# A change to a kernel

A Trainium2 kernel in raw Bass. Each change is traced through the code before it is run; then its result is given, and at the end why.

## The inputs

The reference program's inputs, by name, type and shape:

~~~text
x: float32 [8, 128, 256]
ctx_2048: float32 [8, 128, 256]
g_xattn: float32 [1]
g_ffn: float32 [1]
L0_xattn_time_decay: float32 [256]
L0_xattn_time_first: float32 [256]
L0_ffn_gate_w: float32 [16, 256]
L0_ffn_w_gate_up: float32 [16, 256, 352]
L0_ffn_w_down: float32 [16, 176, 256]
L0_ffn_shared_gate_up: float32 [256, 704]
L0_ffn_shared_down: float32 [352, 256]
~~~

## The kernel

This version passes the check below. Parts that the changes do not touch are left out, as marked.

~~~python
from contextlib import ExitStack
import concourse.bass as bass
from concourse import mybir
ALU = mybir.AluOpType
ACT = mybir.ActivationFunctionType
AX = mybir.AxisListType
F32 = mybir.dt.float32
F16 = mybir.dt.float16
BF16 = mybir.dt.bfloat16
U32 = mybir.dt.uint32
I32 = mybir.dt.int32
P = 128
EPS = 1e-5
NEG = -1e38
def gated_wkv_moe(nc, x, ctx_in, g_xattn, g_ffn, decay, first, gate_w, w_gate_up, w_down, s_gate_up, s_down, out):
    NB, T, D = x.shape
    NE, _, J2 = w_gate_up.shape
    J = J2 // 2
    S2 = s_gate_up.shape[1]
    SJ = S2 // 2
    NTOK = NB * T
    DC = D // P
    JH = J // 2
    PAIRS = 2 * NTOK
    NT = PAIRS // P + NE - 1
    NTP = 32
    SEQ = 2 * DC
    TP = T + 1
    NCH = NB // 2
    BESIDE = [[], [], [0, 1, 2], [3, 4, 5]]
    LAST = [6, 7]
    SCH = [(k * P, min(P, SJ - k * P)) for k in range((SJ + P - 1) // P)]
    assert T == P and DC == 2 and NT < NTP and JH <= P and PAIRS <= 2048
    xn_rows = nc.dram_tensor("xn_rows", (NTOK, D), F32, kind="Internal").ap()
    y_rows = nc.dram_tensor("y_rows", (PAIRS + NT * P, D), F32, kind="Internal").ap()
    with ExitStack() as ctx:
        def sb(name, shape, dt=F32):
            return ctx.enter_context(nc.sbuf_tensor(name, shape, dt))
        def psum(name, shape, dt=F32):
            return ctx.enter_context(nc.psum_tensor(name, shape, dt))
        def sem(name):
            return ctx.enter_context(nc.semaphore(name))
# ... lines 43 to 45 left out
        s_dn = sb("s_dn", [P, len(SCH), D])
        gate_rows = sb("gate_rows", [NE, D])
        gate_t = sb("gate_t", [P, DC, NE])
        x1 = sb("x1", [P, NB, D])
# ... lines 50 to 53 left out
        yw, e2v, num, den, diff = wk[:, 0:2], wk[:, 2:4], wk[:, 4], wk[:, 5], wk[:, 6:8]
        y2 = xg[:, 0:2 * NB, :].rearrange("p (b k) d -> p b k d", k=2)
        xn = sb("xn", [P, 4, D])
# ... lines 57 to 73 left out
        tg = sb("tg", [P, 2])
        xnT = sb("xnT", [P, NB, DC, P])
        th = sb("th", [P, 2, SJ])
        hs = sb("hs", [P, 2, SJ])
        hsT = sb("hsT", [P, 2, len(SCH), P])
        lg = sb("lg", [P, NB, NE])
        top = sb("top", [P, NB, 8])
        topi = sb("topi", [P, NB, 8], U32)
        mask = sb("mask", [P, 2, NB, NE], BF16)
        both = sb("both", [P, NB + 1, NE], BF16)
        tiles = sb("tiles", [P, NE])
        ends = sb("ends", [P, NE])
# ... lines 86 to 93 left out
        row_hot = free[:, 0:hot_words].bitcast(F16).rearrange("p (q r) -> p q r", r=P)
        tile_hot = free[:, hot_words:hot_words + tile_words].bitcast(F16).rearrange("p (q i) -> p q i", i=NTP)
        tile_val = free[:, hot_words + tile_words:hot_words + 2 * tile_words].bitcast(F16).rearrange("p (q i) -> p q i", i=NTP)
        at = hot_words + 2 * tile_words
# ... lines 98 to 103 left out
        ended = free[0:1, at:at + NTP * NE].rearrange("p (i e) -> p i e", e=NE)
        at += NTP * NE
        esub = free[:, at:at + NB * NE].rearrange("p (b e) -> p b e", e=NE)
        pad_val = sb("pad_val", [P, NTP])
        pair_u = sb("pair_u", [P, NTP], U32)
        token_u = sb("token_u", [P, NTP], U32)
        owner_f = sb("owner_f", [1, NTP])
        owner = sb("owner", [1, NTP], I32)
# ... lines 112 to 119 left out
        ident = sb("ident", [P, P])
# ... lines 121 to 124 left out
        iota_t = sb("iota_t", [P, NTP])
# ... lines 126 to 128 left out
        pad_row = sb("pad_row", [P, NTP])
        bank_in = psum("bank_in", [P, 2, 512])
        bank_y = psum("bank_y", [P, 512])
        bank_x = psum("bank_x", [P, 512])
        bank_l = psum("bank_l", [P, 512])
# ... lines 134 to 161 left out
        yw_turned = sem("yw_turned")
        x1_ready = sem("x1_ready")
        xn_ready = sem("xn_ready")
        xn_turned = sem("xn_turned")
        xnT_ready = sem("xnT_ready")
        gate_turned = sem("gate_turned")
        gate_ready = sem("gate_ready")
        logits_ready = sem("logits_ready")
        sgu_ready = sem("sgu_ready")
        sth_ready = sem("sth_ready")
        hs_ready = sem("hs_ready")
        hs_turned = sem("hs_turned")
        hsT_ready = sem("hsT_ready")
        sy_ready = sem("sy_ready")
        sy_added = sem("sy_added")
        both_ready = sem("both_ready")
        ranks_ready = sem("ranks_ready")
# ... lines 179 to 181 left out
        owner_ready = sem("owner_ready")
# ... lines 183 to 208 left out
        def _(sp):
            for c in range(NCH):
                sp.dma_start(x1[:, 2 * c:2 * c + 2, :], x_dram[:, 2 * c:2 * c + 2, :]).then_inc(x_in[c], 16)
            sp.dma_start(gate_rows[:], gate_w).then_inc(small_in, 16)
            sp.dma_start(s_gu[:], s_gate_up.rearrange("(c p) j -> p c j", p=P)).then_inc(shared_in, 16)
            for k, (at, n) in enumerate(SCH):
                sp.dma_start(s_dn[0:n, k, :], s_down[at:at + n, :]).then_inc(shared_in, 16)
            for q in range(4):
                sp.dma_start(w_gu[:, 4 * q:4 * q + 4], wgu_dram[:, 4 * q:4 * q + 4]).then_inc(experts_in, 16)
                sp.dma_start(w_dn[:, 4 * q:4 * q + 4], wdn_dram[:, 4 * q:4 * q + 4]).then_inc(experts_in, 16)
            for b in range(NB):
                sp.wait_ge(xn_ready, b + 1)
                sp.dma_start(xn_dram[:, b, :], xn[:, b % 4, :]).then_inc(xn_stored[b % 4], 16)
            sp.wait_ge(rows_scattered[0], 16 * ((NT + 1) // 2))
            sp.wait_ge(rows_scattered[1], 16 * (NT // 2))
# ... lines 224 to 226 left out
            for b in range(NB):
                sp.wait_ge(out_ready, b + 1)
                sp.dma_start(out_dram[:, b, :], x1[:, b, :]).then_inc(out_stored, 16)
            sp.wait_ge(out_stored, 16 * NB)
        @block.gpsimd
        def _(pool):
            steps = [0]
            def do(ins):
                steps[0] += 1
                ins.then_inc(pool_step, 1)
            def settle():
                pool.wait_ge(pool_step, steps[0])
            do(pool.memset(ident[:], 0.0))
# ... lines 240 to 244 left out
            settle()
            def rsqrt(which, c):
                pool.wait_ge(var_ready, NCH * which + c + 1)
                pair = slice(2 * c, 2 * c + 2)
                pool.tensor_tensor(rstd[:, which, pair], vpe[:, pair], neg_half[:, pair],
                                   ALU.pow).then_inc(rstd_ready, 1)
# ... lines 251 to 258 left out
            pool.iota(iota_e[:], pattern=[[1, NE]], base=0, channel_multiplier=0, **kw).then_inc(consts_ready, 1)
            pool.iota(iota_t[:], pattern=[[1, NTP]], base=0, channel_multiplier=0, **kw).then_inc(consts_ready, 1)
            pool.iota(iota_r[:], pattern=[[1, P]], base=0, channel_multiplier=0, **kw).then_inc(consts_ready, 1)
            pool.iota(pair_no[:], pattern=[[NTOK, 2], [P, NB]], base=1, channel_multiplier=1, **kw).then_inc(consts_ready, 1)
            pool.iota(limits[:], pattern=[[P, NB]], base=0, channel_multiplier=0, **kw).then_inc(consts_ready, 1)
            pool.iota(pad_row[:], pattern=[[P, NTP]], base=PAIRS + 1, channel_multiplier=1, **kw).then_inc(consts_ready, 1)
            for c in range(NCH):
                pool.wait_ge(exps_ready, c + 1)
                if c >= 2:
                    pool.wait_ge(yw_ready, c - 1)
                pool.tensor_tensor(e2v[:, c % 2], ex[:, c % 2, 2, :, 1:TP], kv[:, c, 1, :, 1:TP],
                                   ALU.mult).then_inc(e2v_ready, 1)
                rsqrt(1, c)
            def gather(i):
                pool.indirect_dma_start(xg[:, i % 4, :], None, xn_rows,
                                        bass.IndirectOffsetOnAxis(token_u[:, i:i + 1], 0)).then_inc(rows_gathered[i % 4], 16)
            def scatter(i):
                pool.wait_ge(yt_ready, i + 1)
                pool.indirect_dma_start(y_rows, bass.IndirectOffsetOnAxis(pair_u[:, i:i + 1], 0),
                                        yt[:, i % 2, :], None).then_inc(rows_scattered[i % 2], 16)
            pool.wait_ge(indices_ready, 2)
            for q in range(4):
                pool.wait_ge(xn_stored[q], 16 * (NB // 4))
            AHEAD = 4
# ... lines 283 to 291 left out
        def _(act):
# ... lines 293 to 299 left out
            act.wait_ge(small_in, 16 * 5)
            act.activation(tg[:], gates[:], ACT.Tanh).then_inc(gates_ready, 1)
            act.activation(wcol[:], cols[:, 0, :], ACT.Exp).then_inc(gates_ready, 1)
            def norm_in(b):
                act.wait_ge(shift_ready, b // 2 + 1)
                act.activation(kn[:, b, :], x1[:, b, :], ACT.Identity, bias=shift[:, 0, b:b + 1],
                               scale=rstd[:, 0, b:b + 1]).then_inc(kn_ready, 1)
            def move_kv(b):
                c = b // 2
                act.wait_ge(in_turned, b + 1)
                act.activation(kv[:, c, :, DC * (b % 2):DC * (b % 2) + DC, 1:TP],
                               bank_in[:, b % 2, :].rearrange("p (k s t) -> p k s t", k=2, s=DC),
                               ACT.Copy).then_inc(kv_ready, 1)
            def exps(c):
                act.wait_ge(diff_ready, c + 1)
                if c == 0:
                    act.wait_ge(decay_ready, 3)
                if c >= 2:
                    act.wait_ge(yw_ready, c - 1)
                    act.wait_ge(e2v_ready, c - 1)
                e = ex[:, c % 2]
                n = 0
                for k in range(DC):
                    a = diff[:, c % 2, k:SEQ:DC, :]
                    w, u, neg_w, neg_u = wcol[:, k:k + 1], cols[:, 1, k:k + 1], neg_cols[:, 0, k:k + 1], neg_cols[:, 1, k:k + 1]
                    for kind, (scale, bias) in enumerate(((-1.0, u), (-1.0, neg_w), (1.0, neg_u), (1.0, w))):
                        act.activation(e[:, kind, k:SEQ:DC, 1:TP], a, ACT.Relu, bias=bias,
                                       scale=scale).then_inc(relu_done, 1)
                act.wait_ge(relu_done, 4 * DC * (c + 1))
                flat = e[:, :, :, 1:TP].rearrange("p k s t -> p (k s) t")
                act.activation(flat, flat, ACT.Exp, scale=-1.0).then_inc(exps_ready, 1)
            def move_xnT(b):
                act.wait_ge(xn_turned, b + 1)
                act.activation(xnT[:, b], bank_x[:, 0:DC * P].rearrange("p (c t) -> p c t", c=DC),
                               ACT.Copy).then_inc(xnT_ready, 1)
            def shared_tanh(b):
                act.wait_ge(sgu_ready, b + 1)
                if b >= 2:
                    act.wait_ge(hs_ready, b - 1)
                act.activation(th[:, b % 2], sg_banks[b % 2][:, 0, 0:SJ], ACT.Tanh, scale=0.5).then_inc(sth_ready, 1)
            def move_hsT(b):
                act.wait_ge(hs_turned, b + 1)
                if b >= 2:
                    act.wait_ge(sy_ready, b - 1)
                full = SJ // P
                act.activation(hsT[:, b % 2, 0:full, :], bank_h[:, 0:full * P].rearrange("p (k t) -> p k t", t=P),
                               ACT.Copy).then_inc(hsT_ready, 1)
                rest = SCH[full][1]
                act.activation(hsT[0:rest, b % 2, full, :], bank_h[0:rest, full * P:(full + 1) * P],
                               ACT.Copy).then_inc(hsT_ready, 1)
            def move_gate():
                act.wait_ge(gate_turned, 1)
                act.activation(gate_t[:], bank_h[:, 0:DC * NE].rearrange("p (c e) -> p c e", c=DC),
                               ACT.Copy).then_inc(gate_ready, 1)
            norm_in(0)
            norm_in(1)
# ... lines 356 to 367 left out
            move_kv(5)
            norm_in(6)
            norm_in(7)
            move_kv(6)
            move_kv(7)
            for c in range(NCH):
                for n, b in enumerate(BESIDE[c]):
                    if n >= 2:
                        move_hsT(b - 2)
                    shared_tanh(b)
                if BESIDE[c]:
                    move_hsT(BESIDE[c][-2])
                    move_hsT(BESIDE[c][-1])
                if c + 2 < NCH:
                    exps(c + 2)
                move_xnT(2 * c)
                move_xnT(2 * c + 1)
            for b in LAST:
                shared_tanh(b)
            for b in LAST:
                move_hsT(b)
            act.wait_ge(esub_ready, 2)
            act.activation(esub, esub, ACT.Exp).then_inc(eexp_ready, 1)
            act.activation(etop[:], etop[:], ACT.Exp).then_inc(eexp_ready, 1)
            def silu(i, par):
                act.wait_ge(gu_ready, i + 1)
                act.activation(sg[:, par, :], gu_bank[par][:, 0:J], ACT.Silu).then_inc(sg_ready, 1)
            def move_y(i, par, reused):
                act.wait_ge(y_ready, i + 1)
                if reused is not None:
                    act.wait_ge(rows_scattered[par], reused)
                act.activation(yt[:, par, :], yo_bank[par][:, 0:D], ACT.Copy).then_inc(yt_ready, 1)
            for i in range(4):
                silu(i, i % 2)
# ... lines 402 to 411 left out
        def _(pe):
            pe.wait_ge(consts_ready, 1)
            pe.wait_ge(small_in, 16 * 5)
            for k in range(DC):
                mm = pe.transpose(bank_h[:, k * NE:(k + 1) * NE], gate_rows[:, k * P:(k + 1) * P], ident[0:NE, 0:NE])
            mm.then_inc(gate_turned, 1)
            def turn_in(b):
                c = b // 2
                pe.wait_ge(kn_ready, b + 1)
                pe.wait_ge(v_in[c], 16)
                if b >= 2:
                    pe.wait_ge(kv_ready, b - 1)
                for s, rows in enumerate((kn, v_rows)):
                    for k in range(DC):
                        at = (s * DC + k) * P
                        mm = pe.transpose(bank_in[:, b % 2, at:at + P], rows[:, b, k * P:(k + 1) * P], ident[:])
                mm.then_inc(in_turned, 1)
            def turn_yw(b):
                c = b // 2
                pe.wait_ge(yw_ready, c + 1)
                if b >= 1:
                    pe.wait_ge(x1_ready, b)
                for k in range(DC):
                    mm = pe.transpose(bank_y[:, k * P:(k + 1) * P], yw[:, c % 2, DC * (b % 2) + k, :], ident[:])
                mm.then_inc(yw_turned, 1)
            def turn_xn(b):
                pe.wait_ge(xn_ready, b + 1)
                if b >= 1:
                    pe.wait_ge(xnT_ready, b)
                done = sum(x < 2 * NCH and x in sum(BESIDE[:b // 2 + 1], []) for x in range(NB))
                if done:
                    pe.wait_ge(sy_added, done)
                for k in range(DC):
                    mm = pe.transpose(bank_x[:, k * P:(k + 1) * P], xn[:, b % 4, k * P:(k + 1) * P], ident[:])
                mm.then_inc(xn_turned, 1)
            def logits(b):
                pe.wait_ge(xnT_ready, b + 1)
                if b == 0:
                    pe.wait_ge(gate_ready, 1)
                for k in range(DC):
                    mm = pe.matmul(bank_l[:, b * NE:(b + 1) * NE], xnT[:, b, k, :], gate_t[:, k, :],
                                   start=(k == 0), stop=(k == DC - 1))
                mm.then_inc(logits_ready, 1)
            def shared_up(b):
                if b == 0:
                    pe.wait_ge(shared_in, 16 * (1 + len(SCH)))
                if b == 1:
                    pe.wait_ge(kv_ready, NB)
                if b >= 2:
                    pe.wait_ge(hs_ready, b - 1)
                for n in range(2):
                    for k in range(DC):
                        mm = pe.matmul(sg_banks[b % 2][:, n, 0:SJ], xnT[:, b, k, :], s_gu[:, k, n * SJ:(n + 1) * SJ],
                                       start=(k == 0), stop=(k == DC - 1))
                mm.then_inc(sgu_ready, 1)
            def turn_hs(b):
                pe.wait_ge(hs_ready, b + 1)
                if b >= 1:
                    pe.wait_ge(hsT_ready, 2 * b)
                for k, (at, n) in enumerate(SCH):
                    mm = pe.transpose(bank_h[0:n, k * P:(k + 1) * P], hs[:, b % 2, at:at + n], ident[:])
                mm.then_inc(hs_turned, 1)
            def shared_down(b):
                pe.wait_ge(hsT_ready, 2 * b + 2)
                if b >= 1:
                    pe.wait_ge(sy_added, b)
                for k, (at, n) in enumerate(SCH):
                    mm = pe.matmul(bank_x[:, DC * P:DC * P + D], hsT[0:n, b % 2, k, :], s_dn[0:n, k, :],
                                   start=(k == 0), stop=(k == len(SCH) - 1))
                mm.then_inc(sy_ready, 1)
            for b in range(NB):
                turn_in(b)
            for c in range(NCH):
                if BESIDE[c]:
                    b0, b1, b2 = BESIDE[c]
                    shared_up(b0)
                    shared_up(b1)
                    turn_hs(b0)
                    shared_down(b0)
                    turn_hs(b1)
                turn_yw(2 * c)
                turn_yw(2 * c + 1)
                if BESIDE[c]:
                    shared_up(b2)
                    shared_down(b1)
                    turn_hs(b2)
                    shared_down(b2)
                for b in (2 * c, 2 * c + 1):
                    turn_xn(b)
                    logits(b)
            for b in LAST:
                shared_up(b)
            pe.wait_ge(both_ready, 1)
            pe.wait_ge(consts_ready, 11)
            pe.matmul(bank_l[:, 0:(NB + 1) * NE], tri[:], both[:].rearrange("p b e -> p (b e)"), start=True, stop=False)
            for b in range(NB):
                mm = pe.matmul(bank_l[:, (b + 1) * NE:(NB + 1) * NE].rearrange("p (b e) -> p b e", e=NE), ones[:],
                               both[:, b:b + 1, :].to_broadcast([P, NB - b, NE]), start=False, stop=(b == NB - 1))
            mm.then_inc(ranks_ready, 1)
            turn_hs(LAST[0])
            shared_down(LAST[0])
            turn_hs(LAST[1])
            pe.wait_ge(hot_ready, 1)
            for q in range(2 * NB):
                pe.wait_ge(hot_ready, q + 2)
                mm = pe.matmul(bank_y[:, 0:NTP], row_hot[:, q, :], tile_val[:, q, :], start=(q == 0), stop=(q == 2 * NB - 1))
            mm.then_inc(table_ready, 1)
            shared_down(LAST[1])
            def turn_x(i, par, q4, landed):
                pe.wait_ge(rows_gathered[q4], landed)
                for k in range(DC):
                    mm = pe.transpose(t_bank[par][:, k * P:(k + 1) * P], xg[:, q4, k * P:(k + 1) * P], ident[:])
                mm.then_inc(xg_turned, 1)
            def gate_up(i, par, expert):
                pe.wait_ge(xgT_ready, i + 1)
                for k in range(DC):
                    mm = pe.matmul(gu_bank[par][:, 0:J2], xgT[:, par, k, :],
                                   w_gu[:, bass.ds(expert, 1), k, :].rearrange("p a j -> p (a j)"),
                                   start=(k == 0), stop=(k == DC - 1))
                mm.then_inc(gu_ready, 1)
            def turn_h(i, par):
                pe.wait_ge(h_ready, i + 1)
                for k in range(2):
                    mm = pe.transpose(ht_bank[par][0:JH, k * P:(k + 1) * P], h[:, par, k * JH:(k + 1) * JH], ident[:])
                mm.then_inc(h_turned, 1)
            def down(i, par, expert, reused=True):
                pe.wait_ge(hT_ready, i + 1)
                if reused:
                    pe.wait_ge(yt_ready, i - 1)
                for k in range(2):
                    mm = pe.matmul(yo_bank[par][:, 0:D], hT[:, par, k, :],
                                   w_dn[:, bass.ds(expert, 1), k, :].rearrange("p a d -> p (a d)"),
                                   start=(k == 0), stop=(k == 1))
                mm.then_inc(y_ready, 1)
            def owner_of(i):
                return pe.value_load(owner[0:1, bass.ds(i, 1)], min_val=0, max_val=NE - 1)
            def edge(i):
                if i < NT:
                    gate_up(i, i % 2, owner_of(i))
                if 1 <= i <= NT:
                    turn_h(i - 1, (i - 1) % 2)
                if i + 1 < NT:
                    turn_x(i + 1, (i + 1) % 2, (i + 1) % 4, 16 * ((i + 1) // 4 + 1))
                if i >= 2:
                    down(i - 2, i % 2, owner_of(i - 2), reused=(i >= 4))
            pe.wait_ge(owner_ready, 1)
            pe.wait_ge(experts_in, 16 * 8)
            pe.wait_ge(sy_added, NB)
            turn_x(0, 0, 0, 16)
            for i in range(4):
                edge(i)
            ROUNDS = (NT - 4) // 4
# ... lines 564 to 576 left out
        def _(dve):
            steps = [0]
            def do(ins):
                steps[0] += 1
                ins.then_inc(dve_step, 1)
                return steps[0]
            def need(n):
                dve.wait_ge(dve_step, n)
            def settle():
                need(steps[0])
            do(dve.memset(kv[:, :, 0, :, 0:1].rearrange("p c s o -> p c (s o)"), NEG))
            do(dve.memset(decay_t[:], 0.0))
            do(dve.memset(ex[:, :, :, :, 0:1].rearrange("p a k s o -> p (a k) (s o)"), 0.0))
            do(dve.memset(vb[:, :, 0:1], 0.0))
            settle()
            do(dve.memset(decay_t[:, :, 0:1], NEG))
            def variance(which, c):
                a = do(dve.bn_stats(stats[:, 2 * c, :], x1[:, 2 * c, :]))
                if which:
                    add_yw(2 * c + 1)
                b = do(dve.bn_stats(stats[:, 2 * c + 1, :], x1[:, 2 * c + 1, :]))
                need(a)
                do(dve.bn_aggr(mv[:, 2 * c, :], stats[:, 2 * c, :]))
                need(b)
                do(dve.bn_aggr(mv[:, 2 * c + 1, :], stats[:, 2 * c + 1, :]))
                settle()
                dve.tensor_scalar(vpe[:, 2 * c:2 * c + 2], mv[:, 2 * c:2 * c + 2, 1], EPS, None,
                                  ALU.add).then_inc(var_ready, 1)
            def shifts(c):
                dve.wait_ge(rstd_ready, c + 1)
                pair = slice(2 * c, 2 * c + 2)
                dve.scalar_tensor_tensor(shift[:, 0, pair], mv[:, pair, 0], -1.0, rstd[:, 0, pair], ALU.mult,
                                         ALU.mult).then_inc(shift_ready, 1)
            def differences(c):
                dve.wait_ge(kv_ready, 2 * c + 2)
                k_all = kv[:, c, 0].rearrange("p s t -> p (s t)")
                n = do(dve.tensor_tensor_scan(pp[:, c % 2].rearrange("p s t -> p (s t)"),
                                              decay_t[:].rearrange("p s t -> p (s t)"), k_all, NEG, ALU.add, ALU.max))
                yield n
                need(n)
                if c >= 2:
                    dve.wait_ge(relu_done, 4 * DC * (c - 1))
                dve.tensor_tensor(diff[:, c % 2], pp[:, c % 2, :, 0:T], kv[:, c, 0, :, 1:TP],
                                  ALU.subtract).then_inc(diff_ready, 1)
                yield
            def recurrence(c, early, between, after):
                par = c % 2
                e1, e1b, e2, e2b = (ex[:, par, k] for k in range(4))
                v = kv[:, c, 1, :, 1:TP]
                flat = "p s t -> p (s t)"
                dve.wait_ge(exps_ready, c + 1)
                ev = do(dve.tensor_tensor(vb[:, :, 1:TP], e2b[:, :, 1:TP], v, ALU.mult))
                b = do(dve.tensor_tensor_scan(bb[:].rearrange(flat), e1b.rearrange(flat), e2b.rearrange(flat), 0.0,
                                              ALU.mult, ALU.add))
                need(ev)
                a = do(dve.tensor_tensor_scan(aa[:].rearrange(flat), e1b.rearrange(flat), vb[:].rearrange(flat), 0.0,
                                              ALU.mult, ALU.add))
                need(b)
                d = do(dve.tensor_tensor(den, e1[:, :, 1:TP], bb[:, :, 0:T], ALU.mult))
                need(a)
                m = do(dve.tensor_tensor(num, e1[:, :, 1:TP], aa[:, :, 0:T], ALU.mult))
                early()
                need(d)
                d = do(dve.tensor_tensor(den, den, e2[:, :, 1:TP], ALU.add))
                need(m)
                dve.wait_ge(e2v_ready, c + 1)
                m = do(dve.tensor_tensor(num, num, e2v[:, par], ALU.add))
                between()
                need(d)
                d = do(dve.reciprocal(den, den))
                after()
                need(d)
                if c >= 2:
                    dve.wait_ge(yw_turned, 2 * c - 2)
                dve.tensor_tensor(yw[:, par], num, den, ALU.mult).then_inc(yw_ready, 1)
            def add_yw(b):
                dve.wait_ge(yw_turned, b + 1)
                dve.scalar_tensor_tensor(x1[:, b, :], bank_y[:, 0:D], tg[:, 0:1], x1[:, b, :], ALU.mult,
                                         ALU.add).then_inc(x1_ready, 1)
                dve.wait_ge(x1_ready, b + 1)
            def normalise(b):
                if b % 2 == 0:
                    dve.wait_ge(rstd_ready, NCH + b // 2 + 1)
                if b >= 4:
                    dve.wait_ge(xn_stored[b % 4], 16 * (b // 4))
                    dve.wait_ge(xn_turned, b - 3)
                dve.tensor_scalar(xn[:, b % 4, :], x1[:, b, :], mv[:, b, 0:1], rstd[:, 1, b:b + 1],
                                  ALU.subtract, ALU.mult).then_inc(xn_ready, 1)
            def shared_h(b):
                par = b % 2
                dve.wait_ge(sth_ready, b + 1)
                if b >= 2:
                    dve.wait_ge(hs_turned, b - 1)
                do(dve.scalar_tensor_tensor(hs[:, par], th[:, par], 1.0, sg_banks[par][:, 0, 0:SJ], ALU.add, ALU.mult))
                settle()
                dve.scalar_tensor_tensor(hs[:, par], sg_banks[par][:, 1, 0:SJ], 0.5, hs[:, par], ALU.mult,
                                         ALU.mult).then_inc(hs_ready, 1)
            def add_shared(b):
                dve.wait_ge(sy_ready, b + 1)
                dve.scalar_tensor_tensor(x1[:, b, :], bank_x[:, DC * P:DC * P + D], tg[:, 1:2], x1[:, b, :], ALU.mult,
                                         ALU.add).then_inc(sy_added, 1)
            def decays():
                dve.wait_ge(gates_ready, 2)
                do(dve.tensor_copy(neg_cols[:, 0], wcol[:]))
                dve.tensor_scalar(neg_cols[:, 1], cols[:, 1], -1.0, None, ALU.mult).then_inc(decay_ready, 1)
                settle()
                dve.tensor_scalar(wcol[:], wcol[:], -1.0, None, ALU.mult).then_inc(decay_ready, 1)
                dve.wait_ge(decay_ready, 2)
                for k in range(DC):
                    at = decay_t[:, k:SEQ:DC, 1:TP]
                    ins = dve.tensor_scalar(at, at, wcol[:, k:k + 1], None, ALU.add)
                    if k == DC - 1:
                        ins.then_inc(decay_ready, 1)
                    else:
                        do(ins)
            def input_variance(c):
                dve.wait_ge(x_in[c], 16)
                variance(0, c)
# ... lines 695 to 703 left out
            input_variance(3)
            shifts(2)
            for _ in differences(1):
                pass
            shifts(3)
            for c in range(NCH):
                beside = BESIDE[c]
                def shared_first():
                    if beside:
                        shared_h(beside[1])
                def shared_zero():
                    if beside:
                        shared_h(beside[0])
                ahead = differences(c + 2) if c + 2 < NCH else iter(())
                recurrence(c, shared_zero, shared_first, lambda: next(ahead, None))
                next(ahead, None)
                if beside:
                    add_shared(beside[0])
                add_yw(2 * c)
                variance(1, c)
                if beside:
                    add_shared(beside[1])
                    shared_h(beside[2])
                normalise(2 * c)
                normalise(2 * c + 1)
                if beside:
                    add_shared(beside[2])
            dve.wait_ge(logits_ready, NB)
            do(dve.tensor_copy(lg[:].rearrange("p b e -> p (b e)"), bank_l[:, 0:NB * NE]))
            settle()
            for b in range(NB):
                do(dve.max(top[:, b, :], lg[:, b, :]))
            settle()
            for b in range(NB):
                do(dve.max_index(topi[:, b, :], top[:, b, :], lg[:, b, :]))
            settle()
            dve.wait_ge(consts_ready, 11)
            for k in range(2):
                do(dve.tensor_tensor(mask[:, k], iota_e[:].unsqueeze(1).to_broadcast([P, NB, NE]),
                                     topi[:, :, k:k + 1].to_broadcast([P, NB, NE]), ALU.is_equal))
            settle()
            dve.tensor_tensor(both[:, 0:NB, :], mask[:, 0], mask[:, 1], ALU.add).then_inc(both_ready, 1)
            for b in LAST:
                shared_h(b)
# ... lines 748 to 772 left out
            do(dve.tensor_tensor(tile_hot, iota_t[:].unsqueeze(1).to_broadcast([P, 2 * NB, NTP]),
                                 tile_u[:].unsqueeze(2).to_broadcast([P, 2 * NB, NTP]), ALU.is_equal))
            settle()
            dve.tensor_tensor(tile_val, tile_hot, pair_no[:].unsqueeze(2).to_broadcast([P, 2 * NB, NTP]),
                              ALU.mult).then_inc(hot_ready, 1)
            for q in range(2 * NB):
                dve.tensor_scalar(row_hot[:, q, :], iota_r[:], row_f[:, q:q + 1], None,
                                  ALU.is_equal).then_inc(hot_ready, 1)
            do(dve.tensor_tensor(ended, ends[0:1, :].unsqueeze(1).to_broadcast([1, NTP, NE]),
                                 iota_t[0:1, :].unsqueeze(2).to_broadcast([1, NTP, NE]), ALU.is_le))
            settle()
            do(dve.tensor_reduce(owner_f[:], ended, AX.X, ALU.add))
            settle()
            dve.tensor_scalar(owner[:], owner_f[:], float(NE - 1), None, ALU.min).then_inc(owner_ready, 1)
            dve.wait_ge(table_ready, 1)
            do(dve.scalar_tensor_tensor(pad_val[:], bank_y[:, 0:NTP], 0.0, pad_row[:], ALU.is_equal, ALU.mult))
            settle()
            dve.scalar_tensor_tensor(pair_u[:], bank_y[:, 0:NTP], -1.0, pad_val[:], ALU.add,
                                     ALU.add).then_inc(indices_ready, 1)
            dve.wait_ge(indices_ready, 1)
            dve.tensor_single_scalar(token_u[:], pair_u[:], NTOK - 1, ALU.bitwise_and).then_inc(indices_ready, 1)
            add_shared(LAST[0])
            dve.tensor_tensor(esub, lg[:], top[:, :, 0:1].to_broadcast([P, NB, NE]),
                              ALU.subtract).then_inc(esub_ready, 1)
            dve.tensor_tensor(etop[:], top[:, :, 1], top[:, :, 0], ALU.subtract).then_inc(esub_ready, 1)
            add_shared(LAST[1])
            dve.wait_ge(eexp_ready, 2)
            do(dve.tensor_reduce(esum[:], esub, AX.X, ALU.add))
# ... lines 801 to 806 left out
            settle()
            def move_x(i, par):
                dve.wait_ge(xg_turned, i + 1)
                dve.tensor_copy(xgT[:, par].rearrange("p c t -> p (c t)"), t_bank[par][:, 0:DC * P]).then_inc(xgT_ready, 1)
            def gated(i, par):
                dve.wait_ge(sg_ready, i + 1)
                dve.tensor_tensor(h[:, par, :], sg[:, par, :], gu_bank[par][:, J:J2], ALU.mult).then_inc(h_ready, 1)
            def move_h(i, par):
                dve.wait_ge(h_turned, i + 1)
                dve.tensor_copy(hT[:, par].rearrange("p c t -> p (c t)"), ht_bank[par][0:JH, 0:2 * P]).then_inc(hT_ready, 1)
            def edge(i):
                if 1 <= i <= NT:
                    move_h(i - 1, (i - 1) % 2)
                if i + 1 < NT:
                    move_x(i + 1, (i + 1) % 2)
                if i < NT:
                    gated(i, i % 2)
# ... lines 824 to 833 left out
            for b in range(NB):
# ... lines 835 to 838 left out
                dve.scalar_tensor_tensor(x1[:, b, :], y2[:, b, 1, :], wts[:, 1, b:b + 1], x1[:, b, :], ALU.mult,
                                         ALU.add).then_inc(out_ready, 1)
_INS = ['x', 'ctx_2048', 'g_xattn', 'g_ffn', 'L0_xattn_time_decay', 'L0_xattn_time_first', 'L0_ffn_gate_w',
        'L0_ffn_w_gate_up', 'L0_ffn_w_down', 'L0_ffn_shared_gate_up', 'L0_ffn_shared_down']
def kernel(**inputs):
# ... lines 844 to 848 left out
    for name in _INS:
        a = np.ascontiguousarray(inputs[name])
        arrays[f"in_{name}"] = a
        args.append(nc.dram_tensor(f"in_{name}", a.shape, mybir.dt.from_np(a.dtype), kind="ExternalInput").ap())
    out = nc.dram_tensor("out", inputs['x'].shape, F32, kind="ExternalOutput").ap()
# ... lines 854 to 857 left out
~~~

## The check

Each version is built for the chip and then run in the instruction-level simulator with its race detector on. The run must end, and the outputs must be finite and agree with the reference within bounds. A version can fail by a data race, a semaphore race, a deadlock, NaN or inf, wrong values, a read of memory that it has not written, or a refusal by the build. The simulator fills memory that was never written with NaN and refuses most reads of bytes that still belong to an earlier tile.

## Change 1, to the kernel above

~~~diff
--- before.py
+++ after.py
@@ -27,8 +27,7 @@
     SEQ = 2 * DC
     TP = T + 1
     NCH = NB // 2
-    BESIDE = [[], [], [0, 1, 2], [3, 4, 5]]
-    LAST = [6, 7]
+    LAST = [NB - 2, NB - 1]
     SCH = [(k * P, min(P, SJ - k * P)) for k in range((SJ + P - 1) // P)]
     assert T == P and DC == 2 and NT < NTP and JH <= P and PAIRS <= 2048
     xn_rows = nc.dram_tensor("xn_rows", (NTOK, D), F32, kind="Internal").ap()
@@ -167,6 +166,7 @@
         gate_turned = sem("gate_turned")
         gate_ready = sem("gate_ready")
         logits_ready = sem("logits_ready")
+        lg_ready = sem("lg_ready")
         sgu_ready = sem("sgu_ready")
         sth_ready = sem("sth_ready")
         hs_ready = sem("hs_ready")
@@ -328,10 +328,15 @@
                 act.wait_ge(relu_done, 4 * DC * (c + 1))
                 flat = e[:, :, :, 1:TP].rearrange("p k s t -> p (k s) t")
                 act.activation(flat, flat, ACT.Exp, scale=-1.0).then_inc(exps_ready, 1)
-            def move_xnT(b):
-                act.wait_ge(xn_turned, b + 1)
-                act.activation(xnT[:, b], bank_x[:, 0:DC * P].rearrange("p (c t) -> p c t", c=DC),
+            def move_xnT(c):
+                act.wait_ge(xn_turned, c + 1)
+                act.activation(xnT[:, 2 * c:2 * c + 2], bank_x[:].rearrange("p (b c t) -> p b c t", b=2, c=DC),
                                ACT.Copy).then_inc(xnT_ready, 1)
+            def move_logits(c):
+                act.wait_ge(logits_ready, c + 1)
+                act.activation(lg[:, 2 * c:2 * c + 2, :],
+                               bank_l[:, 2 * c * NE:(2 * c + 2) * NE].rearrange("p (b e) -> p b e", e=NE),
+                               ACT.Copy).then_inc(lg_ready, 1)
             def shared_tanh(b):
                 act.wait_ge(sgu_ready, b + 1)
                 if b >= 2:
@@ -371,17 +376,15 @@
             move_kv(6)
             move_kv(7)
             for c in range(NCH):
-                for n, b in enumerate(BESIDE[c]):
-                    if n >= 2:
-                        move_hsT(b - 2)
-                    shared_tanh(b)
-                if BESIDE[c]:
-                    move_hsT(BESIDE[c][-2])
-                    move_hsT(BESIDE[c][-1])
+                if c >= 1:
+                    shared_tanh(2 * c - 2)
+                    shared_tanh(2 * c - 1)
+                    move_hsT(2 * c - 2)
+                    move_hsT(2 * c - 1)
                 if c + 2 < NCH:
                     exps(c + 2)
-                move_xnT(2 * c)
-                move_xnT(2 * c + 1)
+                move_xnT(c)
+                move_logits(c)
             for b in LAST:
                 shared_tanh(b)
             for b in LAST:
@@ -426,31 +429,30 @@
                         at = (s * DC + k) * P
                         mm = pe.transpose(bank_in[:, b % 2, at:at + P], rows[:, b, k * P:(k + 1) * P], ident[:])
                 mm.then_inc(in_turned, 1)
-            def turn_yw(b):
-                c = b // 2
+            def turn_yw(c):
                 pe.wait_ge(yw_ready, c + 1)
-                if b >= 1:
-                    pe.wait_ge(x1_ready, b)
-                for k in range(DC):
-                    mm = pe.transpose(bank_y[:, k * P:(k + 1) * P], yw[:, c % 2, DC * (b % 2) + k, :], ident[:])
+                if c >= 2:
+                    pe.wait_ge(sy_added, 2 * c - 2)
+                for s in range(SEQ):
+                    mm = pe.transpose(bank_y[:, s * P:(s + 1) * P], yw[:, c % 2, s, :], ident[:])
                 mm.then_inc(yw_turned, 1)
-            def turn_xn(b):
-                pe.wait_ge(xn_ready, b + 1)
-                if b >= 1:
-                    pe.wait_ge(xnT_ready, b)
-                done = sum(x < 2 * NCH and x in sum(BESIDE[:b // 2 + 1], []) for x in range(NB))
-                if done:
-                    pe.wait_ge(sy_added, done)
-                for k in range(DC):
-                    mm = pe.transpose(bank_x[:, k * P:(k + 1) * P], xn[:, b % 4, k * P:(k + 1) * P], ident[:])
+            def turn_xn(c):
+                pe.wait_ge(xn_ready, 2 * c + 2)
+                for n in range(2):
+                    for k in range(DC):
+                        at = (DC * n + k) * P
+                        mm = pe.transpose(bank_x[:, at:at + P], xn[:, (2 * c + n) % 4, k * P:(k + 1) * P], ident[:])
                 mm.then_inc(xn_turned, 1)
-            def logits(b):
-                pe.wait_ge(xnT_ready, b + 1)
-                if b == 0:
+            def logits(c):
+                pe.wait_ge(xnT_ready, c + 1)
+                if c == 0:
                     pe.wait_ge(gate_ready, 1)
-                for k in range(DC):
-                    mm = pe.matmul(bank_l[:, b * NE:(b + 1) * NE], xnT[:, b, k, :], gate_t[:, k, :],
-                                   start=(k == 0), stop=(k == DC - 1))
+                else:
+                    pe.wait_ge(lg_ready, c)
+                for b in (2 * c, 2 * c + 1):
+                    for k in range(DC):
+                        mm = pe.matmul(bank_l[:, b * NE:(b + 1) * NE], xnT[:, b, k, :], gate_t[:, k, :],
+                                       start=(k == 0), stop=(k == DC - 1))
                 mm.then_inc(logits_ready, 1)
             def shared_up(b):
                 if b == 0:
@@ -473,32 +475,27 @@
                 mm.then_inc(hs_turned, 1)
             def shared_down(b):
                 pe.wait_ge(hsT_ready, 2 * b + 2)
+                if b < NB - 2:
+                    pe.wait_ge(x1_ready, b // 2 + 2)
                 if b >= 1:
                     pe.wait_ge(sy_added, b)
                 for k, (at, n) in enumerate(SCH):
-                    mm = pe.matmul(bank_x[:, DC * P:DC * P + D], hsT[0:n, b % 2, k, :], s_dn[0:n, k, :],
+                    mm = pe.matmul(bank_y[:, 0:D], hsT[0:n, b % 2, k, :], s_dn[0:n, k, :],
                                    start=(k == 0), stop=(k == len(SCH) - 1))
                 mm.then_inc(sy_ready, 1)
             for b in range(NB):
                 turn_in(b)
             for c in range(NCH):
-                if BESIDE[c]:
-                    b0, b1, b2 = BESIDE[c]
-                    shared_up(b0)
-                    shared_up(b1)
-                    turn_hs(b0)
-                    shared_down(b0)
-                    turn_hs(b1)
-                turn_yw(2 * c)
-                turn_yw(2 * c + 1)
-                if BESIDE[c]:
-                    shared_up(b2)
-                    shared_down(b1)
-                    turn_hs(b2)
-                    shared_down(b2)
-                for b in (2 * c, 2 * c + 1):
-                    turn_xn(b)
-                    logits(b)
+                if c >= 1:
+                    shared_up(2 * c - 2)
+                    shared_up(2 * c - 1)
+                turn_yw(c)
+                if c >= 1:
+                    for b in (2 * c - 2, 2 * c - 1):
+                        turn_hs(b)
+                        shared_down(b)
+                turn_xn(c)
+                logits(c)
             for b in LAST:
                 shared_up(b)
             pe.wait_ge(both_ready, 1)
@@ -514,7 +511,7 @@
             pe.wait_ge(hot_ready, 1)
             for q in range(2 * NB):
                 pe.wait_ge(hot_ready, q + 2)
-                mm = pe.matmul(bank_y[:, 0:NTP], row_hot[:, q, :], tile_val[:, q, :], start=(q == 0), stop=(q == 2 * NB - 1))
+                mm = pe.matmul(bank_x[:, 0:NTP], row_hot[:, q, :], tile_val[:, q, :], start=(q == 0), stop=(q == 2 * NB - 1))
             mm.then_inc(table_ready, 1)
             shared_down(LAST[1])
             def turn_x(i, par, q4, landed):
@@ -592,8 +589,6 @@
             do(dve.memset(decay_t[:, :, 0:1], NEG))
             def variance(which, c):
                 a = do(dve.bn_stats(stats[:, 2 * c, :], x1[:, 2 * c, :]))
-                if which:
-                    add_yw(2 * c + 1)
                 b = do(dve.bn_stats(stats[:, 2 * c + 1, :], x1[:, 2 * c + 1, :]))
                 need(a)
                 do(dve.bn_aggr(mv[:, 2 * c, :], stats[:, 2 * c, :]))
@@ -619,7 +614,7 @@
                 dve.tensor_tensor(diff[:, c % 2], pp[:, c % 2, :, 0:T], kv[:, c, 0, :, 1:TP],
                                   ALU.subtract).then_inc(diff_ready, 1)
                 yield
-            def recurrence(c, early, between, after):
+            def recurrence(c, between):
                 par = c % 2
                 e1, e1b, e2, e2b = (ex[:, par, k] for k in range(4))
                 v = kv[:, c, 1, :, 1:TP]
@@ -635,31 +630,30 @@
                 d = do(dve.tensor_tensor(den, e1[:, :, 1:TP], bb[:, :, 0:T], ALU.mult))
                 need(a)
                 m = do(dve.tensor_tensor(num, e1[:, :, 1:TP], aa[:, :, 0:T], ALU.mult))
-                early()
                 need(d)
                 d = do(dve.tensor_tensor(den, den, e2[:, :, 1:TP], ALU.add))
                 need(m)
                 dve.wait_ge(e2v_ready, c + 1)
-                m = do(dve.tensor_tensor(num, num, e2v[:, par], ALU.add))
+                do(dve.tensor_tensor(num, num, e2v[:, par], ALU.add))
+                need(d)
+                r = do(dve.reciprocal(den, den))
                 between()
-                need(d)
-                d = do(dve.reciprocal(den, den))
-                after()
-                need(d)
+                need(r)
                 if c >= 2:
-                    dve.wait_ge(yw_turned, 2 * c - 2)
+                    dve.wait_ge(yw_turned, c - 1)
                 dve.tensor_tensor(yw[:, par], num, den, ALU.mult).then_inc(yw_ready, 1)
-            def add_yw(b):
-                dve.wait_ge(yw_turned, b + 1)
-                dve.scalar_tensor_tensor(x1[:, b, :], bank_y[:, 0:D], tg[:, 0:1], x1[:, b, :], ALU.mult,
+            def add_yw(c):
+                dve.wait_ge(yw_turned, c + 1)
+                rows = x1[:, 2 * c:2 * c + 2, :]
+                dve.scalar_tensor_tensor(rows, bank_y[:].rearrange("p (b d) -> p b d", b=2), tg[:, 0:1], rows, ALU.mult,
                                          ALU.add).then_inc(x1_ready, 1)
-                dve.wait_ge(x1_ready, b + 1)
+                dve.wait_ge(x1_ready, c + 1)
             def normalise(b):
                 if b % 2 == 0:
                     dve.wait_ge(rstd_ready, NCH + b // 2 + 1)
                 if b >= 4:
                     dve.wait_ge(xn_stored[b % 4], 16 * (b // 4))
-                    dve.wait_ge(xn_turned, b - 3)
+                    dve.wait_ge(xn_turned, b // 2 - 1)
                 dve.tensor_scalar(xn[:, b % 4, :], x1[:, b, :], mv[:, b, 0:1], rstd[:, 1, b:b + 1],
                                   ALU.subtract, ALU.mult).then_inc(xn_ready, 1)
             def shared_h(b):
@@ -673,8 +667,16 @@
                                          ALU.mult).then_inc(hs_ready, 1)
             def add_shared(b):
                 dve.wait_ge(sy_ready, b + 1)
-                dve.scalar_tensor_tensor(x1[:, b, :], bank_x[:, DC * P:DC * P + D], tg[:, 1:2], x1[:, b, :], ALU.mult,
+                dve.scalar_tensor_tensor(x1[:, b, :], bank_y[:, 0:D], tg[:, 1:2], x1[:, b, :], ALU.mult,
                                          ALU.add).then_inc(sy_added, 1)
+            def choose(c):
+                dve.wait_ge(lg_ready, c + 1)
+                do(dve.max(top[:, 2 * c, :], lg[:, 2 * c, :]))
+                n = do(dve.max(top[:, 2 * c + 1, :], lg[:, 2 * c + 1, :]))
+                need(n - 1)
+                do(dve.max_index(topi[:, 2 * c, :], top[:, 2 * c, :], lg[:, 2 * c, :]))
+                need(n)
+                do(dve.max_index(topi[:, 2 * c + 1, :], top[:, 2 * c + 1, :], lg[:, 2 * c + 1, :]))
             def decays():
                 dve.wait_ge(gates_ready, 2)
                 do(dve.tensor_copy(neg_cols[:, 0], wcol[:]))
@@ -707,35 +709,26 @@
                 pass
             shifts(3)
             for c in range(NCH):
-                beside = BESIDE[c]
-                def shared_first():
-                    if beside:
-                        shared_h(beside[1])
-                def shared_zero():
-                    if beside:
-                        shared_h(beside[0])
+                b0, b1 = 2 * c - 2, 2 * c - 1
+                def first_half():
+                    if c >= 1:
+                        shared_h(b0)
+                recurrence(c, first_half)
+                if c >= 1:
+                    shared_h(b1)
                 ahead = differences(c + 2) if c + 2 < NCH else iter(())
-                recurrence(c, shared_zero, shared_first, lambda: next(ahead, None))
                 next(ahead, None)
-                if beside:
-                    add_shared(beside[0])
-                add_yw(2 * c)
+                add_yw(c)
                 variance(1, c)
-                if beside:
-                    add_shared(beside[1])
-                    shared_h(beside[2])
+                if c >= 1:
+                    choose(c - 1)
+                    add_shared(b0)
+                next(ahead, None)
                 normalise(2 * c)
                 normalise(2 * c + 1)
-                if beside:
-                    add_shared(beside[2])
-            dve.wait_ge(logits_ready, NB)
-            do(dve.tensor_copy(lg[:].rearrange("p b e -> p (b e)"), bank_l[:, 0:NB * NE]))
-            settle()
-            for b in range(NB):
-                do(dve.max(top[:, b, :], lg[:, b, :]))
-            settle()
-            for b in range(NB):
-                do(dve.max_index(topi[:, b, :], top[:, b, :], lg[:, b, :]))
+                if c >= 1:
+                    add_shared(b1)
+            choose(NCH - 1)
             settle()
             dve.wait_ge(consts_ready, 11)
             for k in range(2):
@@ -778,19 +771,19 @@
             for q in range(2 * NB):
                 dve.tensor_scalar(row_hot[:, q, :], iota_r[:], row_f[:, q:q + 1], None,
                                   ALU.is_equal).then_inc(hot_ready, 1)
-            do(dve.tensor_tensor(ended, ends[0:1, :].unsqueeze(1).to_broadcast([1, NTP, NE]),
-                                 iota_t[0:1, :].unsqueeze(2).to_broadcast([1, NTP, NE]), ALU.is_le))
-            settle()
-            do(dve.tensor_reduce(owner_f[:], ended, AX.X, ALU.add))
-            settle()
-            dve.tensor_scalar(owner[:], owner_f[:], float(NE - 1), None, ALU.min).then_inc(owner_ready, 1)
             dve.wait_ge(table_ready, 1)
-            do(dve.scalar_tensor_tensor(pad_val[:], bank_y[:, 0:NTP], 0.0, pad_row[:], ALU.is_equal, ALU.mult))
-            settle()
-            dve.scalar_tensor_tensor(pair_u[:], bank_y[:, 0:NTP], -1.0, pad_val[:], ALU.add,
+            do(dve.scalar_tensor_tensor(pad_val[:], bank_x[:, 0:NTP], 0.0, pad_row[:], ALU.is_equal, ALU.mult))
+            settle()
+            dve.scalar_tensor_tensor(pair_u[:], bank_x[:, 0:NTP], -1.0, pad_val[:], ALU.add,
                                      ALU.add).then_inc(indices_ready, 1)
             dve.wait_ge(indices_ready, 1)
             dve.tensor_single_scalar(token_u[:], pair_u[:], NTOK - 1, ALU.bitwise_and).then_inc(indices_ready, 1)
+            do(dve.tensor_tensor(ended, ends[0:1, :].unsqueeze(1).to_broadcast([1, NTP, NE]),
+                                 iota_t[0:1, :].unsqueeze(2).to_broadcast([1, NTP, NE]), ALU.is_le))
+            settle()
+            do(dve.tensor_reduce(owner_f[:], ended, AX.X, ALU.add))
+            settle()
+            dve.tensor_scalar(owner[:], owner_f[:], float(NE - 1), None, ALU.min).then_inc(owner_ready, 1)
             add_shared(LAST[0])
             dve.tensor_tensor(esub, lg[:], top[:, :, 0:1].to_broadcast([P, NB, NE]),
                               ALU.subtract).then_inc(esub_ready, 1)
~~~

### Trace

1. Hunks in order.
 - `BESIDE` removed and `LAST = [NB - 2, NB - 1]`. NB is 8, from `move_kv(7)` and the old list, so `LAST` is still [6, 7].
 - New semaphore `lg_ready`.
 - ACT: `move_xnT` works per pair over all of `bank_x`. New `move_logits` copies `bank_l` to `lg`. The c loop runs the shared expert one pair behind.
 - PE: `turn_yw`, `turn_xn` and `logits` work per pair. `shared_down` writes `bank_y`. The loop is regrouped. The table matmul writes `bank_x`.
 - DVE: `variance` loses its `add_yw`. `recurrence` has one callback. `add_yw` works per pair. `normalise` has a new count. `add_shared` reads `bank_y`. New `choose`. The loop is regrouped. The owner block moves behind `token_u`.

2. Shapes.
 - `turn_xn` uses `at = (DC * n + k) * P`, giving 0, 128, 256, 384: 512 fp32, one 2 KiB bank. `move_xnT` reads it as (b, c, t) = (2, 2, 128) into `xnT[:, 2c:2c+2]`, and the layouts agree.
 - `turn_yw` puts s at s*128, with s = 2*(b%2)+k as the old index had it. `add_yw` reads it as (b d) with D = 256, against `x1` of [P, 2, 256].
 - `add_yw` has one PSUM input, one SBUF input and a [P,1] scalar. The Trainium skill's PSUM page allows VectorE at most one PSUM tensor input, so it is legal.
 - `move_logits` has [P, 2, NE] on both sides, ScalarE reading PSUM. Legal.

3. `bank_y` is now written by `shared_down` as well as by `turn_yw`. Can `turn_yw(1)` overwrite it while `add_yw(0)` reads? It has no wait for c = 1 except `yw_ready`. In trip 0 the PE has already passed `pe.wait_ge(xn_ready, 2)`. That comes from `normalise(0)` and `normalise(1)`, which the DVE issues after `dve.wait_ge(x1_ready, c + 1)`. So the read is complete.
 - `shared_down(0)` needs `x1_ready` >= 2, so `add_yw(1)` is done. `shared_down(1)` needs 2 and `sy_added` >= 1.
 - `turn_yw(2)` needs `sy_added` >= 2, so `add_shared(1)` is done. `shared_down(2)` and `(3)` need `x1_ready` 3.
 - `turn_yw(3)` needs `sy_added` 4. `shared_down(4)` and `(5)` need `x1_ready` 4, the final count.
 - `shared_down(6)` needs `sy_added` 6, and `add_shared(5)` follows `add_yw(3)` on the DVE. `shared_down(7)` needs 7.
 Every switch of owner has a wait.

4. `bank_x`: `turn_xn` lost its `xnT_ready` wait. Can `turn_xn(1)` clobber what `move_xnT(0)` reads? `logits(0)` stands before it with `pe.wait_ge(xnT_ready, c + 1)`, and the PE stops there first. The table matmul comes after `logits(3)`, which waited for `xnT_ready` 4. The old `sy_added` wait is no longer due, since the shared result left this bank.

5. `bank_l`: `logits(c)` for c >= 1 waits `lg_ready` c, so no PE write meets the ACT read in the same bank. The ranks matmul waits `both_ready`, which follows `choose(3)`, which waits `lg_ready` 4: the last ACT read is done. Each logits group is opened and closed before the next, so the `first_mm` clearing harms none.

6. `xn` slots: `normalise(4)` and `(5)` wait `xn_turned` >= 1, and `turn_xn(0)` covers rows 0 and 1. `normalise(6)` and `(7)` wait 2, covering rows 2 and 3. The store waits are unchanged. `yw` slot: `recurrence(2)` waits `yw_turned` >= 1 and `recurrence(3)` waits 2, the right pair counts.

7. Does trip c = 1 hang?
 - ACT trip 0 runs `exps(2)`, which needs `diff_ready` 3. The DVE gives it in trip 0 by the second `next(ahead, None)`, before `normalise(0)`. Then `move_xnT(0)` and `move_logits(0)` follow.
 - PE: `shared_up(0)` and `(1)` need `kv_ready` 8, which ACT gave before its c loop. `turn_yw(1)` needs `yw_ready` 2.
 - DVE: `recurrence(1)` calls `shared_h(0)`, which needs `sth_ready` 1 from ACT's first work of trip 1. It then writes `yw`. `shared_h(1)` needs `sth_ready` 2. `add_yw(1)` needs `yw_turned` 2.
 - `choose(0)` needs `lg_ready` 1, given in ACT trip 0. `add_shared(0)` needs `sy_ready` 1: PE `turn_hs(0)`, ACT `move_hsT(0)`, PE `shared_down(0)`, none of which waits for later DVE work.
 - `move_hsT(1)` needs `turn_hs(1)`, already fed. ACT then reaches `exps(3)`, whose `diff_ready` 4 follows `add_shared(0)` on the DVE. No cycle.
 - `normalise(2)` needs `rstd_ready` 6 from Pool trip 1, which needs only `exps_ready` 2, the var count and e2v. `shared_down(1)` needs `sy_added` 1, given. `add_shared(1)` closes the trip, and `turn_xn(1)` then has `xn_ready` 4.

8. Trips 2 and 3. `shared_up(2)` needs `hs_ready` 1 and `shared_up(3)` needs 2, both from trip 1. `turn_yw(2)` needs `sy_added` 2, the end of DVE trip 1. `recurrence(2)` needs `exps_ready` 3 and `e2v_ready` 3; Pool trip 2 needs `yw_ready` 1. In trips 2 and 3 `exps` is skipped and `iter(())` makes `next` harmless. `turn_yw(3)` needs `sy_added` 4, given by `add_shared(3)` at the end of DVE trip 2. Trip 3 progresses.

9. Tail.
 - `shared_up(6)` and `(7)` need `hs_ready` 5 and 6, from trip 3, and stand before the `both_ready` wait; `choose(3)` does not depend on them.
 - `turn_hs(6)` needs `hsT_ready` 12; `shared_down(6)` needs `sy_added` 6; the table follows `turn_hs(7)`. The DVE waits `table_ready` before `add_shared(6)`, while `shared_down(7)`, which needs `sy_added` 7, is after the table on the PE. No cycle.
 - The owner block finishes before `add_shared(6)`, and the PE waits `owner_ready` only after `shared_down(7)`.

10. Same-engine hazards on the DVE; the Trainium skill's VectorE page says the DRAIN does not make a read-after-write safe. In `recurrence` the num addition lost its step variable. It is issued before the reciprocal, so its step is r - 1; `need(r)` counts both, and the queue is strict FIFO. With `first_half` inside, `shared_h`'s `settle()` waits for even more. In `choose`, `need(n - 1)` covers the first max and `need(n)` the second, and `settle()` follows the last. `add_yw` is followed by its own `x1_ready` wait before `bn_stats`.

11. Does `add_shared` spoil `x1` for a later reader? `add_shared(0)` runs in trip 1, after `normalise(0)` in trip 0. `variance(1, c)` and `normalise` touch rows 2c and 2c+1 only, while `add_shared` in that trip touches 2c-2 and 2c-1. The norm still sees the value without the shared part.

12. Moved table and left-out aliases. `t_bank`, `gu_bank` and the like are left out. If one is `bank_x`, `turn_x(0)` waits `rows_gathered`, which follows `indices_ready` 2, hence both DVE reads of the table. If one is `bank_y`, `sy_added` NB covers it. `sg_banks` is left out too; `shared_up(0)` is earlier by a trip, but ACT had passed every `move_kv` before `xnT_ready` 1. `lg`, `top` and `topi` are tensors of their own, so the earlier writes alias nothing. `ended` sits in its own range of `free`, apart from `esub`.

13. Weighing: no fault found in order, counts, layouts or operands. The riskiest new access is `shared_down` writing `bank_y` beside `turn_yw` and `add_yw`; it is closed by `pe.wait_ge(x1_ready, b // 2 + 2)` and `pe.wait_ge(sy_added, 2 * c - 2)`. The remaining doubt is in the unseen lines. The forecast is a pass.

Verdict before the run: it passes the check (chance of passing: 89 in 100).

### Result

The version passed the check.

## Why change 1 passed

A near version failed with a data race:

~~~text
PsumBankConflict: PSUM bank conflict (core 0): DVE READ(bank_y) and the earlier PE WRITE(bank_y) both use PSUM bank 2, partitions 0-31, and nothing orders them: the earlier instruction is PE instruction #38 and engine DVE is only synchronized with PE instructions through #36.
Prior Instruction I-694 :  PE Matmult out=[dt.float32@bank_y_set+384:[[512, 128], [1, 128]]] in=[dt.float32@ident_set:[[128, 128], [1, 128]], dt.float32@xg_set+4480:[[8192, 128], [1, 128]]] start_tensor_calc=True stop_tensor_calc=True is_transpose=True tile_size=(128, 128) tile_position=(0, 0)  update:S[yw_turned]++1
[cut]
~~~

From that version to this one (the hunks that bear on the fault; 11 others are left out):

~~~diff
--- before.py
+++ after.py
@@ -424,27 +430,28 @@
                         mm = pe.transpose(bank_in[:, b % 2, at:at + P], rows[:, b, k * P:(k + 1) * P], ident[:])
                 mm.then_inc(in_turned, 1)
-            def turn_yw(b):
-                c = b // 2
+            def turn_yw(c):
                 pe.wait_ge(yw_ready, c + 1)
-                if b >= 2:
-                    pe.wait_ge(x1_ready, b - 1)
-                for k in range(DC):
-                    at = (DC * (b % 2) + k) * P
-                    mm = pe.transpose(bank_y[:, at:at + P], yw[:, c % 2, DC * (b % 2) + k, :], ident[:])
+                if c >= 2:
+                    pe.wait_ge(sy_added, 2 * c - 2)
+                for s in range(SEQ):
+                    mm = pe.transpose(bank_y[:, s * P:(s + 1) * P], yw[:, c % 2, s, :], ident[:])
                 mm.then_inc(yw_turned, 1)
-            def turn_xn(b):
-                pe.wait_ge(xn_ready, b + 1)
-                if b >= 1:
-                    pe.wait_ge(xnT_ready, b)
-                for k in range(DC):
-                    mm = pe.transpose(bank_x[:, k * P:(k + 1) * P], xn[:, b % 4, k * P:(k + 1) * P], ident[:])
+            def turn_xn(c):
+                pe.wait_ge(xn_ready, 2 * c + 2)
+                for n in range(2):
+                    for k in range(DC):
+                        at = (DC * n + k) * P
+                        mm = pe.transpose(bank_x[:, at:at + P], xn[:, (2 * c + n) % 4, k * P:(k + 1) * P], ident[:])
                 mm.then_inc(xn_turned, 1)
-            def logits(b):
-                pe.wait_ge(xnT_ready, b + 1)
-                if b == 0:
+            def logits(c):
+                pe.wait_ge(xnT_ready, c + 1)
+                if c == 0:
                     pe.wait_ge(gate_ready, 1)
-                for k in range(DC):
-                    mm = pe.matmul(bank_l[:, b * NE:(b + 1) * NE], xnT[:, b, k, :], gate_t[:, k, :],
-                                   start=(k == 0), stop=(k == DC - 1))
+                else:
+                    pe.wait_ge(lg_ready, c)
+                for b in (2 * c, 2 * c + 1):
+                    for k in range(DC):
+                        mm = pe.matmul(bank_l[:, b * NE:(b + 1) * NE], xnT[:, b, k, :], gate_t[:, k, :],
+                                       start=(k == 0), stop=(k == DC - 1))
                 mm.then_inc(logits_ready, 1)
             def shared_up(b):
@@ -636,11 +641,12 @@
                 need(r)
                 if c >= 2:
-                    dve.wait_ge(yw_turned, 2 * c - 2)
+                    dve.wait_ge(yw_turned, c - 1)
                 dve.tensor_tensor(yw[:, par], num, den, ALU.mult).then_inc(yw_ready, 1)
-            def add_yw(b):
-                dve.wait_ge(yw_turned, b + 1)
-                dve.scalar_tensor_tensor(x1[:, b, :], bank_y[:, D * (b % 2):D * (b % 2) + D], tg[:, 0:1], x1[:, b, :], ALU.mult,
+            def add_yw(c):
+                dve.wait_ge(yw_turned, c + 1)
+                rows = x1[:, 2 * c:2 * c + 2, :]
+                dve.scalar_tensor_tensor(rows, bank_y[:].rearrange("p (b d) -> p b d", b=2), tg[:, 0:1], rows, ALU.mult,
                                          ALU.add).then_inc(x1_ready, 1)
-                dve.wait_ge(x1_ready, b + 1)
+                dve.wait_ge(x1_ready, c + 1)
             def normalise(b):
                 if b % 2 == 0:
~~~

The easiest place to break was `bank_y` within one pair. All four transposes of `turn_yw(c)` now fill the whole bank before the single `mm.then_inc(yw_turned, 1)`. `add_yw(c)` reads it only after `dve.wait_ge(yw_turned, c + 1)`, so no transpose of that pair is still writing.

The near version incremented `yw_turned` per b and waited on `x1_ready` only `if b >= 2`. `turn_yw(1)` could therefore write columns 256 to 511 while `add_yw(0)` read columns 0 to 255. The message shows such a write: `bank_y_set+384`, updating `yw_turned`. A count of PE matmul-type instructions fits: 2 gate transposes, 32 in `turn_in`, 2 for `turn_yw(0)` make 36, and `turn_yw(1)` ends at 38. The DVE reader is not named; `add_yw(0)` is likely.

The rule is the message's "PSUM bank conflict", and the Trainium skill's PSUM page agrees: disjoint columns of one bank and quadrant still collide. In the kernel before the change, `if b >= 1: pe.wait_ge(x1_ready, b)` kept the two apart.

`turn_yw(1)` is kept behind `add_yw(0)` by trip 0's `pe.wait_ge(xn_ready, 2 * c + 2)`, as step 3 says. The later `shared_down` and `turn_yw` writes to the bank are ordered by `pe.wait_ge(x1_ready, b // 2 + 2)`, `pe.wait_ge(sy_added, b)` and `pe.wait_ge(sy_added, 2 * c - 2)`; removing those is not run.

On a chip. No chip run of this version is shown, and a pass in the simulator leaves that open.

The trace in hindsight. The forecast was right. Step 3 decided it for the bank's changes of owner, but no step tested the read against the second half of the same pair, where the near version failed; step 2 only placed the four transposes.

Step 7 is false in "`shared_up(0)` and `(1)` need `kv_ready` 8": only `b == 1` waits for `kv_ready`; `shared_up(0)` waits for `shared_in` at `16 * (1 + len(SCH))`. The absence of a hang stands.

Step 12 rested on left-out lines for `t_bank`, `gu_bank` and `sg_banks`; the pass settles that doubt for the simulator only.

To carry over. When two results share one PSUM bank in separate halves and different engines write and read them, check that the reader of the first half waits for the writer of the second as well, or that this writer waits for that reader: disjoint columns of one bank and quadrant still conflict.
